# A change to a kernel

A Trainium2 kernel in Tile for eight cores. Each change is traced through the code before it is run; then its result is given, and at the end why.

## The inputs

From the reference program:

~~~python
kernel_name = 'mk_conv_seq_d1_conv_nhwc512_0f6552'
_drawn_inputs = setup_float32
def setup_float32(seed: int = 0):
    np.random.seed(seed)
    _w = jnp.asarray
    def _rec_inputs():
        import jax
        import jax.numpy as jnp
        _gk = jax.random.key(0)
        x = -0.0001748 + 1 * jax.random.normal(jax.random.fold_in(_gk, 1), (16, 30, 30, 512), jnp.float32)
        return x
    x = _rec_inputs()
    def _L0_conv_setup():
        import jax, jax.numpy as jnp
        import numpy as np
        D_MODEL = 512
        NUM_HEADS = 8
        BIAS_SIZE = 2 * 30 - 1
        LN_EPS = 1e-05
        def _spatial_bias_matrix(spatial_bias, H, W):
            idx = jnp.arange(H * W)
            hh, ww = (idx // W, idx % W)
            dist = jnp.abs(hh[:, None] - hh[None, :]) + jnp.abs(ww[:, None] - ww[None, :])
            return spatial_bias[:, 0][dist]
        key = jax.random.key(0)
        ks = jax.random.split(key, 12)
        d = D_MODEL
        s = 1.0 / np.sqrt(d)
        inp = {'x': jax.random.normal(ks[0], (16, 30, 30, d), dtype=jnp.float32), 'wq': jax.random.normal(ks[1], (d, d), dtype=jnp.float32) * s, 'bq': jnp.zeros((d,), jnp.float32), 'wk': jax.random.normal(ks[2], (d, d), dtype=jnp.float32) * s, 'bk': jnp.zeros((d,), jnp.float32), 'wv': jax.random.normal(ks[3], (d, d), dtype=jnp.float32) * s, 'bv': jnp.zeros((d,), jnp.float32), 'wo': jax.random.normal(ks[4], (d, d), dtype=jnp.float32) * s, 'bo': jnp.zeros((d,), jnp.float32), 'ln_gamma': jnp.ones((d,), jnp.float32), 'ln_beta': jnp.zeros((d,), jnp.float32), 'spatial_bias': jax.random.normal(ks[5], (BIAS_SIZE, BIAS_SIZE), dtype=jnp.float32) * 0.02}
        return inp
    _L0_conv_all = _L0_conv_setup()
    _L0_conv_in = {k: v for k, v in _L0_conv_all.items() if k in ('wq', 'bq', 'wk', 'bk', 'wv', 'bv', 'wo', 'bo', 'ln_gamma', 'ln_beta', 'spatial_bias', )}
    del _L0_conv_all
    return {
        "x": x,
        "L0_conv_wq": _L0_conv_in["wq"],
        "L0_conv_bq": _L0_conv_in["bq"],
        "L0_conv_wk": _L0_conv_in["wk"],
        "L0_conv_bk": _L0_conv_in["bk"],
        "L0_conv_wv": _L0_conv_in["wv"],
        "L0_conv_bv": _L0_conv_in["bv"],
        "L0_conv_wo": _L0_conv_in["wo"],
        "L0_conv_bo": _L0_conv_in["bo"],
        "L0_conv_ln_gamma": _L0_conv_in["ln_gamma"],
        "L0_conv_ln_beta": _L0_conv_in["ln_beta"],
        "L0_conv_spatial_bias": _L0_conv_in["spatial_bias"],
    }
def setup_float32(seed=0):
    import zlib
    import numpy as np
    out = dict(_drawn_inputs(seed))
    spreads = {'L0_conv_bq': (0.0, 0.8),
     'L0_conv_bk': (0.0, 2.0),
     'L0_conv_bv': (0.0, 0.1),
     'L0_conv_bo': (0.0, 0.1),
     'L0_conv_ln_gamma': (1.0, 0.2),
     'L0_conv_ln_beta': (0.0, 0.1)}
    factors = {'L0_conv_spatial_bias': 39.002}
    for name, (base, spread) in spreads.items():
        noise = np.random.default_rng([zlib.crc32(name.encode()), seed]).standard_normal(out[name].shape)
        drawn = base * np.exp(spread * noise) if base else spread * noise
        out[name] = jnp.asarray(drawn.astype(out[name].dtype))
    for name, factor in factors.items():
        out[name] = (out[name] * factor).astype(out[name].dtype)
    return out
def setup_inputs():
    return {k: jnp.asarray(v).astype(jnp.bfloat16) for k, v in setup_float32(0).items()}
~~~

## The kernel

This version passes the check below.

~~~python
import numpy as np
import concourse.bass as bass
import concourse.masks as masks
from concourse import mybir
from concourse.libnrt import ArmIdentity, get_dma_mask_from_physical
ACT = mybir.ActivationFunctionType
OP = mybir.AluOpType
BF = mybir.dt.bfloat16
F32 = mybir.dt.float32
EPS = 1e-5
NTOK, D, NKT, G = 900, 512, 7, 30
CN = 450
QT = [(0, 128), (128, 128), (256, 128), (384, 66)]
CH = [[(0, 450, QT), (450, 450, QT)],
      [(q, 128, [(0, 128)]) for q in range(0, 768, 128)] + [(q, 66, [(0, 66)]) for q in (768, 834)]]
XT = [[(q0 + t, m) for q0, _, tiles in CH[b] for t, m in tiles] for b in range(2)]
PIECES = [(0, 0, 0, 4), (0, 1, 0, 4)] + [(1, c, 0, 1) for c in range(8)]
def kt_groups(n):
    g = 512 // n
    return [list(range(k, min(k + g, NKT))) for k in range(0, NKT, g)]
def piece_rows(b, c, t0, t1):
    q0, _, tiles = CH[b][c]
    n = sum(m for _, m in tiles[t0:t1])
    return b * NTOK + q0 + tiles[t0][0], n
def input_shard_spec():
    return {"x": (("core_a", "core_b", "hbm"), None, None, None)}
def _rank_table():
    arms = [ArmIdentity(k, n=128) for k in range(128)]
    return {a.logical: a for a in arms}
def kernel(tc, ins, outs):
    nc = tc.nc
    x = ins["x"][:].rearrange("b h w d -> (b h w) d")
    out = outs[0][:].rearrange("b h w d -> (b h w) d")
    W = {n: ins[f"L0_conv_w{n}"] for n in "qkvo"}
    B = {n: ins[f"L0_conv_b{n}"] for n in "qkvo"}
    sbias = ins["L0_conv_spatial_bias"]
    by_rank = _rank_table()
    PE, DVE, ACTE, POOL, SP = nc.tensor, nc.vector, nc.scalar, nc.gpsimd, nc.sync
    import contextlib
    with contextlib.ExitStack() as es:
        cst = es.enter_context(tc.tile_pool(name="cst", bufs=1))
        ppool = es.enter_context(tc.tile_pool(name="pp", bufs=24))
        wk2 = es.enter_context(tc.tile_pool(name="wk2", bufs=2))
        wk3 = es.enter_context(tc.tile_pool(name="wk3", bufs=3))
        ps_sc = es.enter_context(tc.tile_pool(name="ps_sc", bufs=2, space=bass.MemoryType.PSUM))
        ps_m = es.enter_context(tc.tile_pool(name="ps_m", bufs=4, space=bass.MemoryType.PSUM))
        dr = es.enter_context(tc.tile_pool(name="dr", bufs=1, space=bass.MemoryType.DRAM))
        land = [dr.tile([8, piece_rows(*p)[1], D], BF, name=f"land{i}", addr_space="Local")
                for i, p in enumerate(PIECES)]
        HT = dr.tile([G, 59 * G], BF, name="HT", addr_space="Local")
        xn = [cst.tile([128, 8, D], BF, name=f"xn{b}") for b in range(2)]
        wt = {n: cst.tile([128, 4, D], BF, name=f"w{n}") for n in "qkvo"}
        z = cst.tile([G, G], BF, name="z")
        ACTE.dma_start(out=z[:], in_=bass.AP(sbias, 0, [[59, G], [59, G]]))
        def load_x(b, eng):
            for i, n in ((0, 3), (3, 1), (4, 3), (7, 1)) if b == 0 else ((0, 6), (6, 1), (7, 1)):
                r0 = b * NTOK + XT[b][i][0]
                m = XT[b][i][1]
                eng.dma_start(out=xn[b][:m, i:i + n, :], in_=x[r0:r0 + n * m, :].rearrange("(t p) d -> p t d", p=m))
        load_x(0, SP)
        def load_w(n, eng, c0=0, c1=D):
            eng.dma_start(out=wt[n][:, :, c0:c1], in_=W[n][:, c0:c1].rearrange("(t p) o -> p t o", p=128))
        load_w("k", ACTE, 0, 128)
        load_w("q", ACTE, 0, 128)
        load_w("k", ACTE, 128)
        load_w("q", ACTE, 128)
        warm = cst.tile([128, 512], BF, name="warm")
        DVE.memset(warm[:], 0.0)
        dummy = cst.tile([128, 1], F32, name="dummy")
        ACTE.activation(dummy[:], warm[:, 0:1], ACT.Exp)
        ident = cst.tile([128, 128], BF, name="ident")
        masks.make_identity(nc, ident[:])
        perm = cst.tile([G, 59], BF, name="perm")
        POOL.memset(perm[:], 0.0)
        for sgn in (1, -1):
            POOL.affine_select(out=perm[:], in_=perm[:], compare_op=OP.not_equal, fill=1.0,
                               base=-29 * sgn, pattern=[[sgn, 59]], channel_multiplier=-1)
        bc = {}
        def bcast(name, src, eng):
            t = cst.tile([128, D], BF, name=name)
            eng.dma_start(out=t[:], in_=bass.AP(src, 0, [[0, 128], [1, D]]))
            bc[name] = t
        mask = cst.tile([32, 8], F32, name="mask")
        POOL.memset(mask[:], 1.0)
        POOL.affine_select(out=mask[:], in_=mask[:], compare_op=OP.is_ge, fill=0.0,
                           base=0, pattern=[[-4, 8]], channel_multiplier=1)
        POOL.affine_select(out=mask[:], in_=mask[:], compare_op=OP.is_ge, fill=0.0,
                           base=3, pattern=[[4, 8]], channel_multiplier=-1)
        neghalf = cst.tile([128, 1], F32, name="neghalf")
        POOL.memset(neghalf[:], -0.5)
        bqk = {}
        for n in "kq":
            raw = cst.tile([128, 4], BF, name=f"b{n}r")
            POOL.dma_start(out=raw[:], in_=B[n][:].rearrange("(t p) -> p t", p=128))
            bqk[n] = raw
        bcast("bv", B["v"], POOL)
        for n in "kq":
            raw = bqk[n]
            bqk[n] = cst.tile([128, 4], F32, name=f"b{n}f")
            POOL.tensor_copy(bqk[n][:], raw[:])
        E = cst.tile([128, NKT, NTOK], BF, name="E")
        EL = cst.tile([32, NTOK], BF, name="EL")
        hta = HT[:]
        def bias_table():
            zp = ps_m.tile([59, G], F32, name="m")
            PE.matmul(zp[:], perm[:], z[:], start=True, stop=True)
            r = cst.tile([59, 59], BF, name="rtab")
            ACTE.activation(r[:, 29:59], zp[:], ACT.Exp)
            DVE.tensor_copy(bass.AP(r[:].tensor, r[:].offset + 28, [list(r[:].ap[0]), [-1, 29]]), r[:, 30:59])
            hm = cst.tile([59, G, G], BF, name="hm")
            DVE.tensor_copy(hm[:], bass.AP(r[:].tensor, r[:].offset + 29, [list(r[:].ap[0]), [-1, G], [1, G]]))
            load_w("v", SP)
            SP.dma_start(out=bass.AP(hta.tensor, hta.offset, [[G, 59], [59 * G, G], [1, G]]), in_=hm[:])
            for t in (0, 4, 1, 5, 2, 6, 3):
                eng = SP if t < 4 else POOL
                k, end = t * 128, t * 128 + 128
                while k < end:
                    kh, kw = divmod(k, G)
                    n = min(G - kw, end - k)
                    eng.dma_start(
                        out=E[k - t * 128:k - t * 128 + n, t, :],
                        in_=bass.AP(hta.tensor, hta.offset + kw * 59 * G + (29 - kh) * G, [[59 * G, n], [1, NTOK]]))
                    k += n
            for h in range(8):
                SP.dma_start(out=EL[4 * h:4 * h + 4, :],
                             in_=bass.AP(hta.tensor, hta.offset + 26 * 59 * G, [[59 * G, 4], [1, NTOK]]))
            load_x(1, SP)
            bcast("bo", B["o"], SP)
            load_w("o", SP)
            bcast("ga", ins["L0_conv_ln_gamma"], SP)
            bcast("be", ins["L0_conv_ln_beta"], SP)
        xT = [cst.tile([128, 4, NTOK], BF, name=f"xT{b}") for b in range(2)]
        QTt = [[cst.tile([128, NTOK], BF, name=f"Q{b}{j}") for j in range(4)] for b in range(2)]
        KTt = [[cst.tile([128, NTOK], BF, name=f"K{b}{j}") for j in range(4)] for b in range(2)]
        V = [cst.tile([128, NKT, 8, 66], BF, name=f"V{b}") for b in range(2)]
        VL = [cst.tile([128, 8, 66], BF, name=f"VL{b}") for b in range(2)]
        KL = [cst.tile([128, 4, 128], BF, name=f"KL{b}") for b in range(2)]
        PL = [cst.tile([128, NTOK], BF, name=f"PL{b}") for b in range(2)]
        R = cst.tile([128, 40, 8], F32, name="R")
        for b in range(2):
            POOL.memset(KL[b][:], 0.0)
            POOL.memset(VL[b][:], 0.0)
            POOL.memset(V[b][:, :, :, 64:65], 1.0)
            POOL.memset(PL[b][:], 0.0)
        POOL.memset(R[:], 1.0)
        clock, waiting = [0], []
        def later(steps, fn, *a):
            waiting.append((clock[0] + steps, len(waiting), fn, a))
        def step():
            clock[0] += 1
            for w in sorted([w for w in waiting if w[0] <= clock[0]], key=lambda w: w[:2]):
                waiting.remove(w)
                w[2](*w[3])
        def t_x(b, i):
            q0, p = XT[b][i]
            ps = ps_m.tile([128, 4, 128], BF, name="m")
            for d in range(4):
                PE.transpose(ps[:, d, :p], xn[b][:p, i, 128 * d:128 * d + 128], ident[:p, :p])
            o = xT[b][:, :, q0:q0 + p]
            if b == 0 and i % 2:
                later(1, ACTE.copy, o, ps[:, :, :p])
            else:
                later(1, DVE.tensor_copy, o, ps[:, :, :p])
        def add_bo(b, i):
            p = XT[b][i][1]
            POOL.tensor_tensor(xn[b][:p, i, :], xn[b][:p, i, :], bc["bo"][:p, :], OP.add)
        def proj(b, n, j, h):
            dst = (QTt if n == "q" else KTt)[b][j]
            ps = ps_m.tile([128, 512], F32, name="m")
            for d in range(4):
                PE.matmul(ps[:, :CN], wt[n][:, d, 128 * j:128 * j + 128], xT[b][:, d, h * CN:h * CN + CN],
                          start=d == 0, stop=d == 3)
            o = dst[:, h * CN:h * CN + CN]
            if n == "q" or b + j > 0:
                later(1, lambda: ACTE.activation(o, ps[:, :CN], ACT.Identity, bias=bqk[n][:, j:j + 1]))
            else:
                later(1, lambda: DVE.tensor_scalar(o, ps[:, :CN], bqk[n][:, j:j + 1], None, OP.add))
            if n == "k" and h == 1:
                for e in range(2):
                    later(3, POOL.tensor_copy, KL[b][64 * e:64 * e + 64, j, 8 * j + 4 * e:8 * j + 4 * e + 4],
                          dst[64 * e:64 * e + 64, 896:900])
        bvv = bc["bv"][:].rearrange("p (h d) -> p h d", h=8)
        def vproj(b, t):
            ps = ps_m.tile([128, 512], F32, name="m")
            for d in range(4):
                PE.matmul(ps[:], xT[b][:, d, 128 * t:128 * t + 128], wt["v"][:, d, :], start=d == 0, stop=d == 3)
            later(1, DVE.tensor_tensor, V[b][:, t, :, 0:64], ps[:].rearrange("p (h d) -> p h d", h=8), bvv, OP.add)
        xl = {}
        def xrep(b):
            xl[b] = cst.tile([128, 4, 32, 4], BF, name="xl")
            POOL.tensor_copy(xl[b][:], xT[b][:, :, 896:900].unsqueeze(2).to_broadcast([128, 4, 32, 4]))
        def vleft(b):
            ps = ps_m.tile([128, 512], F32, name="m")
            for d in range(4):
                PE.matmul(ps[:], xl[b][:, d, :, :].rearrange("p a b -> p (a b)"), wt["v"][:, d, :], start=d == 0, stop=d == 3)
            tmp = cst.tile([32, 8, 64], F32, name="vltmp")
            def evac():
                DVE.tensor_tensor(tmp[:], ps[0:32, :].rearrange("p (h d) -> p h d", h=8), bvv[0:32], OP.add)
                DVE.tensor_tensor(VL[b][0:32, :, 0:64], tmp[:], mask[:].unsqueeze(2).to_broadcast([32, 8, 64]), OP.mult)
                DVE.tensor_copy(VL[b][0:32, :, 64:65], mask[:].unsqueeze(2))
            later(1, evac)
        def sleft(b, c):
            ps = ps_m.tile([128, 512], F32, name="m")
            for j in range(4):
                PE.matmul(ps[:, :CN], KL[b][:, j, :], QTt[b][j][:, c * CN:c * CN + CN], start=j == 0, stop=j == 3)
            p = PL[b][:, c * CN:c * CN + CN]
            later(1, lambda: ACTE.activation(p[0:32, :], ps[0:32, :CN], ACT.Exp, scale=0.125))
            later(3, DVE.tensor_tensor, p[0:32, :], p[0:32, :], EL[:, c * CN:c * CN + CN], OP.mult)
        P = {}
        def score(u, ks):
            b, c, j = u
            q0, n, _ = CH[b][c]
            nk = len(ks)
            ps = ps_sc.tile([128, 2, 512], F32, name="sc")
            p = ppool.tile([128, 2, 512], BF, name="P")
            for i, k in enumerate(ks):
                P[u, k] = (p, i * n)
                for h in range(2):
                    PE.matmul(ps[:, h, i * n:i * n + n], KTt[b][j][64 * h:64 * h + 64, 128 * k:128 * k + 128],
                              QTt[b][j][64 * h:64 * h + 64, q0:q0 + n], start=True, stop=True)
            ACTE.activation(p[:, :, :nk * n], ps[:, :, :nk * n], ACT.Exp, scale=0.125)
            on_pool = c < 6 and ks[0] == 4 if nk > 1 else ks[0] in (2, 5)
            eng = POOL if on_pool else DVE
            if nk == 1:
                return (eng.tensor_tensor, p[:, :, :n], p[:, :, :n],
                        E[:, ks[0], q0:q0 + n].unsqueeze(1).to_broadcast([128, 2, n]), OP.mult)
            pv = p[:, :, :nk * n].rearrange("p h (k q) -> p h k q", k=nk)
            return (eng.tensor_tensor, pv, pv,
                    E[:, ks[0]:ks[0] + nk, q0:q0 + n].unsqueeze(1).to_broadcast([128, 2, nk, n]), OP.mult)
        ctx = {}
        ctxT = {}
        def av(u, half):
            b, c, j = u
            cq0, n, tiles = CH[b][c]
            if half == 0:
                ctx[u] = wk3.tile([128, 4, 128], BF, name="ctx")
            pst = ps_m.tile([128, 512], F32, name="m")
            ps = pst[:, 0:260].rearrange("p (a h d) -> p a h d", a=2, h=2)
            mine = tiles[2 * half:2 * half + 2]
            for qi, (q0, m) in enumerate(mine):
                PE.matmul(ps[:m, qi, :, :], PL[b][:, cq0 + q0:cq0 + q0 + m], VL[b][:, 2 * j:2 * j + 2, 0:65],
                          start=qi == 0, stop=False, skip_group_check=True)
            for qi, (q0, m) in enumerate(mine):
                for h in range(2):
                    for kt in range(NKT):
                        p, o = P[u, kt]
                        PE.matmul(ps[:m, qi, h, :], p[:, h, o + q0:o + q0 + m], V[b][:, kt, 2 * j + h, 0:65],
                                  start=False, stop=kt == NKT - 1, skip_group_check=True)
            rr = R[:, units.index(u), 4 * half:4 * half + 4].rearrange("p (a h) -> p a h", a=2)
            if len(mine) == 2 and mine[1][1] == 128:
                groups = [(0, 2, 128)]
            else:
                groups = [(a, a + 1, m) for a, (_, m) in enumerate(mine)]
            def evac():
                for a0, a1, m in groups:
                    DVE.reciprocal(rr[:m, a0:a1, :], ps[:m, a0:a1, :, 64])
                    DVE.tensor_tensor(
                        ctx[u][:m, 2 * half + a0:2 * half + a1, :].rearrange("p a (h d) -> p a h d", h=2),
                        ps[:m, a0:a1, :, 0:64],
                        rr[:m, a0:a1, :].unsqueeze(3).to_broadcast([m, a1 - a0, 2, 64]), OP.mult)
            later(1, evac)
        def ctr(u):
            b, c, j = u
            _, n, tiles = CH[b][c]
            if (b, c) not in ctxT:
                ctxT[b, c] = wk2.tile([128, 4, CN if len(tiles) > 1 else 128], BF, name="ctxT" if len(tiles) > 1 else "ctxTs")
            ps = ps_m.tile([128, 512], BF, name="m")
            for qt, (q0, m) in enumerate(tiles):
                PE.transpose(ps[:, q0:q0 + m], ctx[u][:m, qt, :], ident[:m, :m])
            later(1, DVE.tensor_copy, ctxT[b, c][:, j, :n], ps[:, :n])
        O = {}
        def oproj(b, c, qt):
            cq0, _, tiles = CH[b][c]
            q0, m = tiles[qt]
            i = [t for t, _ in XT[b]].index(cq0 + q0)
            if qt == 0:
                O[b, c] = (cst.tile([128, 4, D], BF, name=f"o{b}{c}") if len(tiles) > 1
                           else wk3.tile([128, 1, D], BF, name="o1"))
            ps = ps_m.tile([128, 512], F32, name="m")
            for j in range(4):
                PE.matmul(ps[:m, :], ctxT[b, c][:, j, q0:q0 + m], wt["o"][:, j, :], start=j == 0, stop=j == 3)
            st = wk3.tile([128, 6], F32, name="st")
            mv = wk3.tile([128, 2], F32, name="mv")
            rs = wk3.tile([128, 2], F32, name="rs")
            rt = wk3.tile([128, D], F32, name="rt")
            yt = wk3.tile([128, D], BF, name="yt")
            later(1, DVE.tensor_tensor, rt[:m, :], ps[:m, :], xn[b][:m, i, :], OP.add)
            def stats():
                DVE.bn_stats(st[:m, :], rt[:m, :])
                DVE.bn_aggr(mv[:m, :], st[:m, :])
                POOL.tensor_scalar(rs[:m, 0:1], mv[:m, 1:2], EPS, None, OP.add)
                POOL.tensor_tensor(rs[:m, 0:1], rs[:m, 0:1], neghalf[:m, :], OP.pow)
                POOL.tensor_scalar(rs[:m, 1:2], mv[:m, 0:1], rs[:m, 0:1], -1.0, OP.mult, OP.mult)
            def norm():
                ACTE.activation(yt[:m, :], rt[:m, :], ACT.Identity, bias=rs[:m, 1:2], scale=rs[:m, 0:1])
            def scale():
                DVE.tensor_tensor(yt[:m, :], yt[:m, :], bc["ga"][:m, :], OP.mult)
                DVE.tensor_tensor(O[b, c][:m, qt, :], yt[:m, :], bc["be"][:m, :], OP.add)
            later(2, stats)
            later(5, norm)
            later(7, scale)
        outk = out.rearrange("(k r) d -> k r d", k=8)
        def send(cc, i):
            b, c, t0, t1 = PIECES[i]
            o = O[b, c]
            r0, n = piece_rows(*PIECES[i])
            parts, at = [], 0
            nf = sum(1 for _, m in CH[b][c][2][t0:t1] if m == 128)
            if nf:
                parts.append((0, nf * 128, o[:, t0:t0 + nf, :]))
            if nf < t1 - t0:
                parts.append((nf * 128, 66, o[:66, t1 - 1, :]))
            def rows(ap, n):
                return ap.rearrange("(t p) d -> p t d", p=128) if n >= 128 else ap
            for arm in tc.SwitchCoreId([mybir.EngineType.Pool, mybir.EngineType.SP], n=128):
                rank = arm.logical % 8
                base = arm.logical - rank
                if rank == 0:
                    if i == 0:
                        cc.wait_entry_barrier(synchronizes=[l[:] for l in land])
                    for p0, pn, src in parts:
                        SP.dma_start(out=rows(out[r0 + p0:r0 + p0 + pn, :], pn), in_=src)
                    cnt = sum(len(parts) *
                              get_dma_mask_from_physical(by_rank[base + k].pa.phys, arm.pa.phys).bit_count()
                              for k in range(1, 8))
                    cc.wait_inc(cc.sems[i], cnt, acquire=[land[i][:]])
                    SP.dma_start(out=outk[1:8, r0:r0 + n, :], in_=land[i][1:8, :, :])
                else:
                    dst = by_rank[base].pa
                    kw = dict(remote_sem=cc.sems[i], pid=dst.pnc, routing_id=dst.rid,
                              dma_engine_mask=get_dma_mask_from_physical(arm.pa.phys, dst.phys))
                    for p0, pn, src in parts:
                        cc.remote_dma(rows(land[i][rank, p0:p0 + pn, :], pn), src, **kw)
        units = [(b, c, j) for b in range(2) for c in range(len(CH[b])) for j in range(4)]
        kts = [(u, k) for u in units for k in kt_groups(CH[u[0]][u[1]][1])]
        bursts = [kts[i:i + 2] for i in range(0, len(kts), 2)]
        unit_start, unit_end = {}, {}
        for i, bu in enumerate(bursts):
            for u, k in bu:
                unit_start.setdefault(u, i)
                unit_end[u] = i
        with tc.collective(replica_groups=[list(range(8))], shared_outs=[l[:] for l in land], sems=len(PIECES)) as cc:
            with tc.manual_schedule(engines={mybir.EngineType.PE, mybir.EngineType.DVE, mybir.EngineType.Activation,
                                                  mybir.EngineType.Pool, mybir.EngineType.SP}):
                wp = ps_m.tile([128, 512], F32, name="m")
                for i in range(8):
                    PE.matmul(wp[:], warm[:, 0:128], warm[:], start=True, stop=True)
                for i in range(4):
                    t_x(0, i)
                    step()
                step()
                bias_table()
                for i in range(4, 8):
                    t_x(0, i)
                    step()
                for n, h in (("k", 0), ("q", 0), ("k", 1), ("q", 1)):
                    proj(0, n, 0, h)
                    step()
                xrep(0)
                F = []
                def add(name, dl, cost, pre, fn, *a):
                    F.append((dl, len(F), name, cost, pre, fn, a))
                for j in range(1, 4):
                    for n in "kq":
                        for h in range(2):
                            add((n, 0, j, h), unit_start[(0, 0, j)] - 2, 0.95, [], proj, 0, n, j, h)
                for b in range(2):
                    first = 2 if b == 0 else unit_start[(1, 0, 0)] - 2
                    for t in range(NKT):
                        add(("v", b, t), first + t * (1 if b == 0 else 0.7), 1.08, [(("x", b, 7), 2)], vproj, b, t)
                    if b:
                        add(("xl", b), first - 3, 0.0, [(("x", b, 7), 2)], xrep, b)
                    add(("vl", b), first + (6.5 if b == 0 else 4), 1.08, [(("xl", b), 2)], vleft, b)
                for i in range(8):
                    add(("x", 1, i), unit_start[(0, 1, 1)] + i / 4, 0.27, [(("u", (0, 0, 1)), 2)], t_x, 1, i)
                for j in range(4):
                    for n in "kq":
                        for h in range(2):
                            add((n, 1, j, h), unit_start[(1, 0, j)] - 4 + j, 0.95, [(("x", 1, 7), 2)], proj, 1, n, j, h)
                for b in range(2):
                    for c in range(2):
                        for i in range(4):
                            add(("bo", b, 4 * c + i), unit_start[(0, 0, 3) if b == 0 else (0, 1, 2)] + 2 * (4 * c + i), 0.0,
                                [(("x", b, 7), 2), (("u", (0, 0, 2)), 2)], add_bo, b, 4 * c + i)
                        pre = [((n, b, j, 1), 2) for n in "kq" for j in range(4)]
                        add(("sl", b, c), (unit_end[(0, c, 0)] + (4 if c == 0 else -2)) if b == 0 else unit_start[(1, 0, 3)] + c, 0.95, pre, sleft, b, c)
                nb = len(bursts)
                OPDL = {(0, 0): unit_end[(0, 0, 3)] + 9, (0, 1): unit_end[(0, 1, 3)] + 8}
                for ui, u in enumerate(units):
                    b, c, j = u
                    tiles = CH[b][c][2]
                    big = len(tiles) > 1
                    dl = unit_end[u] + (7 if big else 5 if c < 2 else 3)
                    q0, n, _ = CH[b][c]
                    pre = [(("u", u), 2)] + [(("sl", b, h), 3) for h in range(2) if q0 < h * CN + CN and q0 + n > h * CN] + [
                        (("v", b, NKT - 1), 2), (("vl", b), 2)]
                    nh = (len(tiles) + 1) // 2
                    for h in range(nh):
                        add(("av", u, h), dl + 0.1 * h, 1.1 if big else 0.55, pre, av, u, h)
                    add(("ct", u), dl + (1.2 if big else 0.8), 0.27 if big else 0.1,
                        [(("av", u, nh - 1), 1)], ctr, u)
                    if j == 3:
                        for qt in range(len(tiles)):
                            odl = OPDL[b, c] + 2 * qt if big else dl + 1
                            add(("op", b, c, qt), odl, 1.08, [(("ct", (b, c, jj)), 1) for jj in range(4)],
                                oproj, b, c, qt)
                        for i, (pb, pc, t0, t1) in enumerate(PIECES):
                            if (pb, pc) == (b, c):
                                add(("send", i), (OPDL[b, c] + 2 * t1 - 1.5) if big else dl + 1.1, 0.0,
                                    [(("op", b, c, t1 - 1), 0)], later, 8, send, cc, i)
                F.sort()
                early = sum(f[3] for f in F if f[0] < 32)
                emitted = {("x", 0, 7): -9, ("xl", 0): -9, ("k", 0, 0, 1): -9, ("q", 0, 0, 1): -9}
                complete = set(emitted)
                done = 0.0
                def ready(f, i):
                    return all(p in complete and (i is None or emitted[p] + lag <= i) for p, lag in f[4])
                def run(f, i):
                    F.remove(f)
                    before = list(waiting)
                    f[5](*f[6])
                    emitted[f[2]] = i
                    new = [w[0] - clock[0] for w in waiting if w not in before]
                    if new:
                        later(max(new), complete.add, f[2])
                    else:
                        complete.add(f[2])
                    if f[3]:
                        step()
                        if mults and mults[0][0] <= i:
                            multiply()
                    return f[3]
                mults = []
                def multiply():
                    _, u, end, m = mults.pop(0)
                    m[0](*m[1:])
                    if end:
                        complete.add(("u", u))
                for i, bu in enumerate(bursts):
                    done0 = done
                    for u, k in bu:
                        mults.append((i + (3 if i < 2 else 2 if i < 5 else 1), u, NKT - 1 in k, score(u, k)))
                        if NKT - 1 in k:
                            emitted["u", u] = i
                    step()
                    while F:
                        due = next((f for f in F if f[0] <= i and ready(f, None)), None)
                        cand = next((f for f in F if ready(f, i)), None)
                        if due is not None:
                            done += run(due, i)
                        elif cand is not None and (done < early * (i + 1) / 32 if i < 30 else done < done0 + 2.2):
                            done += run(cand, i)
                        else:
                            break
                    while mults and mults[0][0] <= i:
                        multiply()
                    print("BURST", i, round(done - done0, 2))
                while mults:
                    multiply()
                while F:
                    f = next((f for f in F if ready(f, None)), None)
                    if f is None:
                        step()
                    else:
                        run(f, nb + 9)
                while waiting:
                    step()
~~~

## The check

Each version is built for the chip and then run in the instruction-level simulator with its race detector on. The run must end, and the outputs must be finite and agree with the reference within bounds. A version can fail by a data race, a semaphore race, a deadlock, NaN or inf, wrong values, a read of memory that it has not written, or a refusal by the build. The simulator fills memory that was never written with NaN and refuses most reads of bytes that still belong to an earlier tile. Tile gives a tile its slot at its first write; tiles of one tag take their slots in the order in which the code first writes them, while other ready work may be reordered; a deadlock over slots is found when the kernel is built.

## Change 1, to the kernel above

~~~diff
--- before.py
+++ after.py
@@ -288,6 +288,7 @@
             def stats():
                 DVE.bn_stats(st[:m, :], rt[:m, :])
                 DVE.bn_aggr(mv[:m, :], st[:m, :])
+            def rstd():
                 POOL.tensor_scalar(rs[:m, 0:1], mv[:m, 1:2], EPS, None, OP.add)
                 POOL.tensor_tensor(rs[:m, 0:1], rs[:m, 0:1], neghalf[:m, :], OP.pow)
                 POOL.tensor_scalar(rs[:m, 1:2], mv[:m, 0:1], rs[:m, 0:1], -1.0, OP.mult, OP.mult)
@@ -297,8 +298,9 @@
                 DVE.tensor_tensor(yt[:m, :], yt[:m, :], bc["ga"][:m, :], OP.mult)
                 DVE.tensor_tensor(O[b, c][:m, qt, :], yt[:m, :], bc["be"][:m, :], OP.add)
             later(2, stats)
-            later(5, norm)
-            later(7, scale)
+            later(4, rstd)
+            later(7, norm)
+            later(9, scale)
         outk = out.rearrange("(k r) d -> k r d", k=8)
         def send(cc, i):
             b, c, t0, t1 = PIECES[i]
@@ -390,24 +392,24 @@
                     b, c, j = u
                     tiles = CH[b][c][2]
                     big = len(tiles) > 1
-                    dl = unit_end[u] + (7 if big else 5 if c < 2 else 3)
+                    dl = unit_end[u] + (7 if big else 6)
                     q0, n, _ = CH[b][c]
-                    pre = [(("u", u), 2)] + [(("sl", b, h), 3) for h in range(2) if q0 < h * CN + CN and q0 + n > h * CN] + [
+                    pre = [(("u", u), 2 if big else 4)] + [(("sl", b, h), 3) for h in range(2) if q0 < h * CN + CN and q0 + n > h * CN] + [
                         (("v", b, NKT - 1), 2), (("vl", b), 2)]
                     nh = (len(tiles) + 1) // 2
                     for h in range(nh):
                         add(("av", u, h), dl + 0.1 * h, 1.1 if big else 0.55, pre, av, u, h)
-                    add(("ct", u), dl + (1.2 if big else 0.8), 0.27 if big else 0.1,
-                        [(("av", u, nh - 1), 1)], ctr, u)
+                    add(("ct", u), dl + (1.2 if big else 3), 0.27 if big else 0.1,
+                        [(("av", u, nh - 1), 1 if big else 2)], ctr, u)
                     if j == 3:
                         for qt in range(len(tiles)):
-                            odl = OPDL[b, c] + 2 * qt if big else dl + 1
-                            add(("op", b, c, qt), odl, 1.08, [(("ct", (b, c, jj)), 1) for jj in range(4)],
+                            odl = OPDL[b, c] + 2 * qt if big else dl + 5
+                            add(("op", b, c, qt), odl, 1.08, [(("ct", (b, c, jj)), 1 if big else 2) for jj in range(4)],
                                 oproj, b, c, qt)
                         for i, (pb, pc, t0, t1) in enumerate(PIECES):
                             if (pb, pc) == (b, c):
-                                add(("send", i), (OPDL[b, c] + 2 * t1 - 1.5) if big else dl + 1.1, 0.0,
-                                    [(("op", b, c, t1 - 1), 0)], later, 8, send, cc, i)
+                                add(("send", i), (OPDL[b, c] + 2 * t1 - 1.5) if big else dl + 5.1, 0.0,
+                                    [(("op", b, c, t1 - 1), 0)], later, 12, send, cc, i)
                 F.sort()
                 early = sum(f[3] for f in F if f[0] < 32)
                 emitted = {("x", 0, 7): -9, ("xl", 0): -9, ("k", 0, 0, 1): -9, ("q", 0, 0, 1): -9}
~~~

### Trace

1. The hunks in order:
   - `stats` is split. The three Pool lines on `rs` move to a new `rstd`.
   - `rstd` is queued at 4 steps, `norm` moves from 5 to 7, and `scale` from 7 to 9. Tags touched, three slots each: `st`, `mv`, `rs`, `rt`, `yt` and, for small chunks, `o1`.
   - For small units (batch 1) the `av` deadline becomes `unit_end + 6`, and the lag on `("u", u)` becomes 4. Touched: `P` (24 slots), `ctx` (3 slots), `m` in PSUM (4 slots).
   - For small units `ct` moves from `dl + 0.8` to `dl + 3`, with lag 2. Touched: `ctx`, `ctxTs` (2 slots), `m`.
   - For small chunks `op` goes to `dl + 5` with ct lag 2, and `send` to `dl + 5.1`. Every send is now queued 12 steps later.

2. Does the `rstd` split read anything early? `stats` writes `mv` at step 2, `rstd` reads it at 4, `norm` reads `rs` at 7, and `scale` reads `yt` at 9. The closure captures the same `rs`, `mv` and `m`. Operands and engines are unchanged, all in SBUF. Each writer is emitted before its reader, so the order holds.

3. Can `send` be emitted before `O` is written? `run` adds `later(max(new), complete.add, f[2])`, now with max 9, so `op` completes only after `scale` is emitted. `send` needs `op` complete and then waits 12 more steps. Semaphore counts, `land` ranges and arms are untouched. This closes.

4. Burst numbers:
   - Batch 0 has 8 units of 7 groups, 56 scores, 28 bursts.
   - Batch 1 chunks 0 to 5 have 2 groups per unit, so one unit per burst: unit (1,c,j) is burst 28+4c+j, and (1,5,3) is burst 51.
   - Chunks 6 and 7 have one group (512//66 = 7), so two units share a burst: c=6 in 52,52,53,53 and c=7 in 54,54,55,55.
   - `nb` is 56.

5. Do the `P` slots run out? At burst 33 the live tiles are at most 7 of unit (0,1,3), whose av is due at 34, plus 12 of bursts 28 to 33. Burst 34 adds 2, making 21 of 24. In the steady state an av falls due 6 bursts after its score, about 14 tiles. The tail holds fewer. No shortage.

6. Do the three `ctx` slots suffice with one unit per burst? `ctx[u]` is first written on DVE in `evac` and last read by the PE transpose in `ctr`. For a unit ending at e, av is due at e+6 and ct at e+9. The av of unit e+3 is also due at e+9, but `F.append((dl, len(F), ...` breaks the tie in favour of the earlier-added ct. Live tiles: e, e+1, e+2, then ct(e) frees one before av(e+3). At the join with batch 0, big ct 35.2 sorts before av 36, so three also hold there. Candidate runs (av at e+4, ct at e+6) behave no worse. The count sits exactly at three.

7. What happens when two units share a burst? The deadlines are:
   - c=5: av 54, 55, 56, 57; ct 57, 58, 59, 60.
   - c=6: av 58, 58, 59, 59; ct 61, 61, 62, 62.
   - c=7: av 60, 60, 61, 61; ct 63, 63, 64, 64.

   The burst loop ends at i=55. Av of c=6 needs `emitted + 4`, at least 56, so none runs in the loop. Ct(5,2) is not due, and as a candidate it needs its av at 53 or earlier, while that av is ready only at 54. So ct(5,2) and ct(5,3) always fall into the drain `while F:`, which takes the first ready entry in sorted order.

8. The drain order from there is: av(6,0), av(6,1), ct(5,2), av(6,2), av(6,3), ct(5,3), av(7,0), av(7,1), ct(6,0). Ops and sends of c=5 come at 62 or later. Each `run` with a cost calls `step()`, so each evac or copy is emitted on DVE right after its PE work. Entering av(6,0), live `ctx` holds (5,2) and (5,3).

9. Walk of the slots:
   - evac(6,0) takes the third `ctx` slot.
   - evac(6,1) has no slot until the ct(5,2) transposes. PE issues those next and has a free `m` slot, so this resolves.
   - evac(6,2) has none until ct(5,3): live (5,3), (6,0), (6,1). On PE, av(6,2) and av(6,3) hold two `m` slots and ct(5,3) takes a third. This resolves too, and evac(6,2) takes the slot and frees its `m`.
   - evac(6,3) then needs a fourth slot: live (6,0), (6,1), (6,2). The first release is ct(6,0).

10. Can PE reach ct(6,0)? `m` is held by av(6,3), whose evac is blocked, and by ct(5,3), whose DVE copy into `ctxT` was emitted after evac(6,3) and stands behind it. Av(7,0) and av(7,1) take the other two, and their evacs are also behind. That is all four of `bufs=4`. The `ps_m.tile` of ct(6,0) needs a fifth slot, which only DVE can free. DVE waits for the `ctx` release by ct(6,0). The cycle is closed.

11. Could DVE pass the blocked evac and do the ct(5,3) copy first? `tc.manual_schedule(engines={... DVE ...})` names DVE and PE, so their code order is kept. The Trainium skill's PSUM page also calls VectorE's queue strict FIFO. Nothing else drains `m`: `score` uses `ps_sc`, and all scores are over. In the old code ct of c=5 was due at `dl + 0.8`, at most 54.8, before av of c=6 at 55, and ct(6,0) at 55.8 came before av(6,2) at 56, so the pile-up did not arise.

12. Remaining places: `ctxTs` for c=7 is first written at 63, after op(1,5) at 62 has released one of two. `o1`, `rt`, `yt` and `rs` serve one op per chunk, within three slots. No fault there.

13. The only fault found is the slot cycle between `ctx` and `m` in the drain. It follows from the fixed emission order and does not depend on timing. The prediction is a deadlock found when the kernel is built. What remains uncertain is how strictly the manual schedule binds DVE.

Verdict before the run: it deadlocks (chance of passing: 10 in 100).

### Result

The version deadlocked.

~~~text
concourse.bass_interp.DeadlockException: Deadlock detected!
Tile ctx_4269 (needed by I-4288, InstTensorTensor from kernel.py::257) is waiting for a slot of tag 'ctx' (without tag= or offset=, a tile's tag is its name) of pool 'wk3' (bufs=3); all of that tag's slots are held by ctx_4206, ctx_4225, ctx_4250.
Tile m_4494 (needed by I-4495, InstMatmult from kernel.py::269) is waiting for a slot of tag 'm' (without tag= or offset=, a tile's tag is its name) of pool 'ps_m' (bufs=4); all of that tag's slots are held by m_4270, m_4289, m_4454, m_4475.
If the tiles on a line above must be live at the same time, raise bufs= for their tag or give some of them another tag.
Core 0, ins I-4452, InstTensorCopy from kernel.py::153 deadlocked waiting for instruction I-4288, InstTensorTensor from kernel.py::257 to start in instruction I-4452
Core 0, ins I-4470, InstReciprocal from kernel.py::256 deadlocked waiting for instruction I-4452, InstTensorCopy from kernel.py::153 to start in instruction I-4470
Core 0, ins I-4471, InstTensorTensor from kernel.py::257 deadlocked waiting for instruction I-4470, InstReciprocal from kernel.py::256 to complete in instruction I-4471
Core 0, ins I-4471, InstTensorTensor from kernel.py::257 deadlocked waiting for instruction I-4288, InstTensorTensor from kernel.py::257 to start in instruction I-4471
Core 0, ins I-4472, InstTensorTensor from kernel.py::298 deadlocked waiting for instruction I-4471, InstTensorTensor from kernel.py::257 to start in instruction I-4472
Core 0, ins I-4473, InstTensorTensor from kernel.py::299 deadlocked waiting for instruction I-4472, InstTensorTensor from kernel.py::298 to complete in instruction I-4473
Core 0, ins I-4491, InstReciprocal from kernel.py::256 deadlocked waiting for instruction I-4473, InstTensorTensor from kernel.py::299 to start in instruction I-4491
[cut]
~~~

## Trying a fix

Steps 9 and 10 hold. I-4288 is evac(6,3), writing ctx_4269; the holders are (6,0), (6,1), (6,2). I-4452 is the ct(5,3) copy, m_4454 and m_4475 are av(7,0) and av(7,1), and I-4495 is ct(6,0). Six small `ctx` slots keep the new deadlines.

~~~diff
--- before.py
+++ after.py
@@ -43,4 +43,5 @@
         wk2 = es.enter_context(tc.tile_pool(name="wk2", bufs=2))
         wk3 = es.enter_context(tc.tile_pool(name="wk3", bufs=3))
+        wk6 = es.enter_context(tc.tile_pool(name="wk6", bufs=6))
         ps_sc = es.enter_context(tc.tile_pool(name="ps_sc", bufs=2, space=bass.MemoryType.PSUM))
         ps_m = es.enter_context(tc.tile_pool(name="ps_m", bufs=4, space=bass.MemoryType.PSUM))
@@ -234,5 +235,6 @@
             cq0, n, tiles = CH[b][c]
             if half == 0:
-                ctx[u] = wk3.tile([128, 4, 128], BF, name="ctx")
+                ctx[u] = (wk3.tile([128, 4, 128], BF, name="ctx") if len(tiles) > 1
+                          else wk6.tile([128, 1, 128], BF, name="ctxs"))
             pst = ps_m.tile([128, 512], F32, name="m")
             ps = pst[:, 0:260].rearrange("p (a h d) -> p a h d", a=2, h=2)
~~~

The drain peaks at six live small tiles, (6,0) to (6,3), (7,0) and (7,1), so no evac waits for ct(6,0). Small units use only index 0 of dimension 1. The pool adds 6 x 256 = 1536 bytes per partition to roughly 207700, under about 212,800. `ctxTs` and `o1` get their releases in order. The space total and a fault hidden later in the drain remain as risks. Chance of passing: 88 in 100.

The patched version passed the check.

The run confirms that six slots for the small units let the build finish and the outputs agree; the patched version was not run on a chip. It cures the fault and keeps the new deadlines and lags, giving up only 1536 bytes per partition. It does not show that six is the smallest count that works.

## Why change 1 failed

The rule, stated under "The check", is that a tile needs a slot at its first write. On engines kept in code order, a first write without a slot also holds back every later instruction on its engine, including those that would free the slots the release needs. Before the change, `ct` at `dl + 0.8` protected these lines: ct(6,0) at 55.8 sorted before av(6,2) at 56.

On a chip. The build stops while the instructions are being ordered, so no program exists and nothing reaches a chip.

The trace in hindsight. The forecast of a deadlock was right, by the true cause. Steps 9 and 10 decided it, and the patched version bears them out: with slots enough for the drain, the check passes.

One sentence of step 6 is too strong: "Candidate runs (av at e+4, ct at e+6) behave no worse." A candidate ct waits two bursts after its own av. If the av of e, e+1 and e+2 all run in burst e+6, the av of e+3 is a ready candidate at e+7 and ct(e) only at e+8, so four `ctx` tiles can be live inside the burst loop. The message reports no deadlock there.

Step 5 leaves out that the second half of the av of (0,1,3) is due at 34.1, hence at burst 35, so its bound is 23 of 24 and its conclusion stands.

Step 12 says that `rt`, `yt` and `rs` serve one op per chunk. That holds for batch 1 only, since each chunk of batch 0 runs `oproj` four times through the same three slots. The patched version leaves these tags at three slots and passes, so they cause no fault.

The remaining doubt, how strictly the manual schedule binds DVE, is settled: the message reports the blocked copy waiting for the evacuation ahead of it "to start", so DVE did not pass it.

To carry over. When a change delays the last reader of a pooled tile against later writers, list the emission order through the final drain, where units may share a burst. Count that tag's live tiles there, together with the PSUM slots the releasing instruction itself needs.
